# Whole fused kernel, first version: layernorm, two-row attention gate, fp16-split FFN with sparsemax LoRA, hand-placed semaphores on five engines

A Trainium2 kernel in raw Bass, reviewed for correctness before it was run.

## The reference

~~~python
import numpy as np
import jax
import jax.numpy as jnp
def _softmax(x, axis=-1):
    return jax.nn.softmax(x, axis=axis)
def _gelu(x):
    return jax.nn.gelu(x, approximate=True)
def _silu(x):
    return jax.nn.silu(x)
def _sigmoid(x):
    return jax.nn.sigmoid(x)
def _layernorm(x, axis=-1, eps=1e-05):
    m = jnp.mean(x, axis=axis, keepdims=True)
    v = jnp.var(x, axis=axis, keepdims=True)
    return (x - m) / jnp.sqrt(v + eps)
def _scatter_add(tgt, idx, src, axis=0):
    return tgt.at[idx].add(src)
def _segment_sum(src, seg, n):
    return jax.ops.segment_sum(src, seg, n)
kernel_name = 'mk_recurrent_d1_jaxref_r2_e43003'
def setup_inputs(seed: int=0):
    np.random.seed(seed)
    _w = jnp.asarray
    def _L0_attn_setup():
        import jax, jax.numpy as jnp
        import numpy as np
        B, C, L = (64, 256, 2048)
        key = jax.random.key(seed)
        x = jax.random.normal(key, (B, C, L), dtype=jnp.float32)
        return {'x': x}
    _L0_attn_in = _L0_attn_setup()
    def _L0_ffn_setup():
        import jax, jax.numpy as jnp
        import numpy as np
        def sparsemax(z):
            E = z.shape[-1]
            z_sorted = -jnp.sort(-z, axis=-1)
            z_cum = jnp.cumsum(z_sorted, axis=-1)
            k = jnp.arange(1, E + 1, dtype=z.dtype)
            support = 1.0 + k * z_sorted > z_cum
            k_z = jnp.sum(support, axis=-1, keepdims=True)
            tau_sum = jnp.take_along_axis(z_cum, k_z.astype(jnp.int32) - 1, axis=-1)
            tau = (tau_sum - 1.0) / k_z.astype(z.dtype)
            return jnp.maximum(z - tau, 0.0)
        key = jax.random.key(seed)
        ks = jax.random.split(key, 6)
        B, S, D_IN, D_OUT, E, R = (8, 1024, 2048, 2048, 8, 16)
        x = jax.random.normal(ks[0], (B, S, D_IN), dtype=jnp.float32)
        W_base = jax.random.normal(ks[1], (D_OUT, D_IN), dtype=jnp.float32) * D_IN ** (-0.5)
        b_base = jax.random.normal(ks[2], (D_OUT,), dtype=jnp.float32) * 0.01
        W_router = jax.random.normal(ks[3], (E, D_IN), dtype=jnp.float32) * D_IN ** (-0.5)
        b_router = jnp.zeros((E,), dtype=jnp.float32)
        lora_A = jax.random.normal(ks[4], (E, D_IN, R), dtype=jnp.float32) * D_IN ** (-0.5)
        lora_B = jnp.zeros((E, R, D_OUT), dtype=jnp.float32)
        return {'x': x, 'W_base': W_base, 'b_base': b_base, 'W_router': W_router, 'b_router': b_router, 'lora_A': lora_A, 'lora_B': lora_B}
    _L0_ffn_in = _L0_ffn_setup()
    _d = {'L0_attn_x': _L0_attn_in['x'], 'L0_ffn_W_base': _L0_ffn_in['W_base'], 'L0_ffn_b_base': _L0_ffn_in['b_base'], 'L0_ffn_W_router': _L0_ffn_in['W_router'], 'L0_ffn_b_router': _L0_ffn_in['b_router'], 'L0_ffn_lora_A': _L0_ffn_in['lora_A'], 'L0_ffn_lora_B': _L0_ffn_in['lora_B']}
    _x0 = _d['L0_attn_x']
    _d['L0_attn_x'] = jax.random.normal(jax.random.fold_in(jax.random.key(seed), 1), (2, 2048, 2048), dtype=_x0.dtype)
    del _x0
    return _d
def reference(L0_attn_x, L0_ffn_W_base, L0_ffn_b_base, L0_ffn_W_router, L0_ffn_b_router, L0_ffn_lora_A, L0_ffn_lora_B):
    def _L0_attn_ref(x):
        import jax, jax.numpy as jnp
        import numpy as np
        B, C, L = (64, 256, 2048)
        b, c, l = x.shape
        q = jnp.transpose(x, (2, 0, 1))
        scale = jnp.asarray(c, x.dtype) ** 0.5
        scores = jnp.einsum('lnc,lmc->lnm', q, q) / scale
        prob = jax.nn.softmax(scores, axis=-1)
        msg = jnp.einsum('lnm,lmc->lnc', prob, q)
        return x + jnp.transpose(msg, (1, 2, 0))
    def _L0_ffn_ref(x, W_base, b_base, W_router, b_router, lora_A, lora_B):
        import jax, jax.numpy as jnp
        import numpy as np
        def sparsemax(z):
            E = z.shape[-1]
            z_sorted = -jnp.sort(-z, axis=-1)
            z_cum = jnp.cumsum(z_sorted, axis=-1)
            k = jnp.arange(1, E + 1, dtype=z.dtype)
            support = 1.0 + k * z_sorted > z_cum
            k_z = jnp.sum(support, axis=-1, keepdims=True)
            tau_sum = jnp.take_along_axis(z_cum, k_z.astype(jnp.int32) - 1, axis=-1)
            tau = (tau_sum - 1.0) / k_z.astype(z.dtype)
            return jnp.maximum(z - tau, 0.0)
        base_out = jnp.einsum('bsd,od->bso', x, W_base) + b_base
        logits = jnp.einsum('bsd,ed->bse', x, W_router) + b_router
        weights = sparsemax(logits)
        h = jnp.einsum('bsd,edr->bser', x, lora_A)
        expert_out = jnp.einsum('bser,bse,ero->bso', h, weights, lora_B)
        return base_out + expert_out
    x = L0_attn_x
    xn = _layernorm(x, axis=-1)
    s = _L0_attn_ref(xn)
    g = _silu(_L0_ffn_ref(xn, L0_ffn_W_base, L0_ffn_b_base, L0_ffn_W_router, L0_ffn_b_router, L0_ffn_lora_A, L0_ffn_lora_B))
    x = x + s * g
    return x
_drawn_inputs = setup_inputs
def setup_inputs(seed=0):
    import zlib
    import numpy as np
    out = dict(_drawn_inputs(seed))
    spreads = {'L0_ffn_b_router': (0.0, 0.658), 'L0_ffn_lora_B': (0.0, 0.1)}
    factors = {'L0_ffn_b_base': 8.0}
    for name, (base, spread) in spreads.items():
        noise = np.random.default_rng([zlib.crc32(name.encode()), seed]).standard_normal(out[name].shape)
        drawn = base * np.exp(spread * noise) if base else spread * noise
        out[name] = jnp.asarray(drawn.astype(out[name].dtype))
    for name, factor in factors.items():
        out[name] = (out[name] * factor).astype(out[name].dtype)
    return out
~~~

## The kernel

A first version; none has passed the check yet.

The kernel keeps the base weight resident in SBUF as scaled fp16 hi/lo pairs and streams normalized row tiles through the PE, with LoRA and router columns in an augmented operand. While the first eight tiles run, it gathers layernorm statistics and the column sums that reduce the two-way softmax to a sigmoid row per batch entry, and parks those tiles' gates in DRAM. A second loop then computes the remaining tiles and finishes all output units. Staging space in `work` is reused from phase to phase, ordered by counted semaphores.

~~~python
def build(nc, x, W, b_base, Wr, b_router, lora_A, lora_B, out, g_dram):
    from contextlib import ExitStack
    import concourse.bass as bass
    from concourse import mybir
    F32, F16, BF16, U32 = mybir.dt.float32, mybir.dt.float16, mybir.dt.bfloat16, mybir.dt.uint32
    ALU = mybir.AluOpType
    ACT = mybir.ActivationFunctionType
    AX = mybir.AxisListType
    ds = bass.ds
    P = 128
    _, C, L = x.shape
    O = W.shape[0]
    E, _, R = lora_A.shape
    ER = E * R
    KB = L // P
    CH = 512
    NQ = L // CH
    BPQ = CH // P
    HALF = KB // 2
    PAIRS = C // P
    AUG = ER + E
    XS = 2.0 ** 8
    EPS = 1e-5
    EXP = 1 << 23
    B_PAIRS = 4
    B_STATS = PAIRS // B_PAIRS
    D_STEPS = B_PAIRS
    D_PAIRS = (PAIRS - B_PAIRS) // D_STEPS
    B_TILES = 2 * B_PAIRS
    WT = O // P
    IT_R, IT_A, IT_AT = WT, WT + 1, WT + 2
    ITEMS = WT + 3
    W_GROUPS = 4 * WT + 8
    ZG = W_GROUPS + 8
    PX = 8
    xr = x.rearrange("b c l -> (b c) l")
    outr = out.rearrange("b c l -> (b c) l")
    with ExitStack() as ctx:
        def sb(name, shape, dt):
            return ctx.enter_context(nc.sbuf_tensor(name, shape, dt))
        def sem(name):
            return ctx.enter_context(nc.semaphore(name))
        w_hi = sb("w_hi", [P, KB, O], F16)
        w_lo = sb("w_lo", [P, KB, O], F16)
        a_hi = sb("a_hi", [P, KB, AUG], F16)
        a_lo = sb("a_lo", [P, KB, AUG], F16)
        b_lora = sb("b_lora", [ER, O], F32)
        unscale = sb("unscale", [P, O], BF16)
        bias = sb("bias", [P, O], F32)
        unscale_aug = sb("unscale_aug", [P, AUG], F32)
        bias_r = sb("bias_r", [P, E], F32)
        xt_hi = sb("xt_hi", [P, 2, KB, P], F16)
        xt_lo = sb("xt_lo", [P, 2, KB, P], F16)
        xc = sb("xc", [P, 2, CH], F32)
        zs = sb("zs", [P, 2, CH], F32)
        ident = sb("ident", [P, P], F32)
        mean = sb("mean", [P, 2, PAIRS + 1], F32)
        rs = sb("rs", [P, 2, PAIRS + 1], F32)
        rstd = sb("rstd", [P, 2, PAIRS + 1], F32)
        nmr = sb("nmr", [P, 2, PAIRS + 1], F32)
        bn = sb("bn", [P, 2, NQ, 6], F32)
        mv = sb("mv", [P, 2, 2], F32)
        vare = sb("vare", [P, 2], F32)
        std = sb("std", [P, 2], F32)
        r2 = sb("r2", [P, 2], F32)
        l1 = sb("l1", [P, ITEMS], F32)
        eb = sb("eb", [P, ITEMS], U32)
        sc = sb("sc", [P, ITEMS], U32)
        us = sb("us", [P, ITEMS], U32)
        isc = sb("isc", [P, ITEMS], F32)
        kio = sb("kio", [P, E], F32)
        one8 = sb("one8", [P, E], F32)
        haug = sb("haug", [P, AUG], F32)
        hw = sb("hw", [P, ER], F32)
        hwT = sb("hwT", [ER, P], F32)
        sp_z = sb("sp_z", [P, E], F32)
        sp_s = sb("sp_s", [P, E], F32)
        sp_c = sb("sp_c", [P, E], F32)
        sp_k = sb("sp_k", [P, E], F32)
        sp_u = sb("sp_u", [P, E], F32)
        sp_v = sb("sp_v", [P, E], F32)
        sp_w = sb("sp_w", [P, E], F32)
        sp_n = sb("sp_n", [P, 4], F32)
        work = sb("work", [P, 4 * L + 1024], F32)
        stage = [work[:, (2 + k) % 4 * L:((2 + k) % 4 + 1) * L] for k in range(4)]
        a_grouped = stage[(WT - 1) % 4]
        diag = [work[:, 4 * L + k * CH:4 * L + (k + 1) * CH] for k in range(2)]
        acc = [work[:, n * L:(n + 1) * L] for n in range(2)]
        xp = [work[:, (2 + n) * L:(3 + n) * L] for n in range(2)]
        dtmp = work[:, 4 * L:4 * L + 1024]
        prow = xp
        xa = [work[:, k * CH:(k + 1) * CH] for k in range(2)]
        xo = [work[:, (2 + k) * CH:(3 + k) * CH] for k in range(2)]
        na = [work[:, (4 + k) * CH:(5 + k) * CH] for k in range(2)]
        gx = [work[:, (6 + k) * CH:(7 + k) * CH] for k in range(2)]
        ones = sb("ones", [P, P], F32)
        zb = [ctx.enter_context(nc.psum_tensor(f"zb{k}", [P, CH], F32)) for k in range(4)]
        tp = [ctx.enter_context(nc.psum_tensor(f"tp{k}", [P, CH], F32)) for k in range(2)]
        hb = ctx.enter_context(nc.psum_tensor("hb", [P, CH], F32))
        hwb = ctx.enter_context(nc.psum_tensor("hwb", [P, CH], F32))
        s_const = sem("s_const")
        s_ident = sem("s_ident")
        s_x0 = sem("s_x0")
        s_item = [sem(f"s_item{k}") for k in range(4)]
        s_l1 = sem("s_l1")
        s_scaled = sem("s_scaled")
        s_wtp = sem("s_wtp")
        s_whi = sem("s_whi")
        s_itdone = sem("s_itdone")
        s_diag = sem("s_diag")
        s_at = sem("s_at")
        s_zused = sem("s_zused")
        s_aug = sem("s_aug")
        s_augu = sem("s_augu")
        s_var = sem("s_var")
        s_std = sem("s_std")
        s_rstd = sem("s_rstd")
        s_xc = [sem(f"s_xc{k}") for k in range(2)]
        s_xn = sem("s_xn")
        s_tp = sem("s_tp")
        s_hi = sem("s_hi")
        s_lo = sem("s_lo")
        s_h = sem("s_h")
        s_hw = sem("s_hw")
        s_hwtp = sem("s_hwtp")
        s_hwT = sem("s_hwT")
        s_z = sem("s_z")
        s_zb = sem("s_zb")
        s_g = sem("s_g")
        s_gst = [sem(f"s_gst{k}") for k in range(2)]
        s_xp = sem("s_xp")
        s_xnp = sem("s_xnp")
        s_acc = sem("s_acc")
        s_d = sem("s_d")
        s_e = sem("s_e")
        s_fin = sem("s_fin")
        s_fl = [sem(f"s_fl{k}") for k in range(2)]
        s_nrm = sem("s_nrm")
        s_out = [sem(f"s_out{k}") for k in range(2)]
        TILES_D = 2 * D_PAIRS
        early = [("early", n, q) for n in range(2) for q in range(NQ)]
        units, before_lo, at_end = [], {}, {}
        per_tile = {}
        for t in range(TILES_D):
            k = min(2, len(early)) if t < TILES_D else 0
            first = [early.pop(0)] if early else []
            second = [early.pop(0)] if early and t < 2 else []
            per_tile[t] = []
            for group in (first, [("tile", t, 0)], [("tile", t, 1)], second + [("tile", t, 2)], [("tile", t, 3)]):
                numbered = [(len(units) + m, u) for m, u in enumerate(group)]
                units += group
                per_tile[t].append(numbered)
        assert not early and len(units) == TILES_D * NQ + 2 * NQ
        UNITS = len(units)
        load_count, total = [], [0, 0]
        for k, u in enumerate(units):
            total[k % 2] += 48 if u[0] == "early" else 32
            load_count.append(total[k % 2])
        fin0 = 2
        def tile_of(i, t):
            return B_TILES + TILES_D * i + t, B_PAIRS + D_PAIRS * i + t // 2, t % 2
        def next_of(j, n):
            return (j, 1) if n == 0 else (j + 1, 0)
        def rows(n, j):
            return ds(j * P + n * C, P)
        def cols(q):
            return slice(q * CH, (q + 1) * CH)
        def unit_place(i, u):
            kind, t, q = u
            if kind == "early":
                return t, i, q, None
            T, j, n = tile_of(i, t)
            return n, j, q, T
        block = ctx.enter_context(nc.Block())
        @block.sync
        def _(sp):
            for n in range(2):
                sp.dma_start(stage[2 + n], xr[rows(n, 0), :]).then_inc(s_x0, 16)
            for m in range(IT_AT):
                if m in (2, 3):
                    sp.wait_ge(s_var, 1)
                if m >= 4:
                    sp.wait_ge(s_itdone, m - 3)
                if m < WT:
                    sp.dma_start(stage[m % 4], W[m * P:(m + 1) * P, :]).then_inc(s_item[m % 4], 16)
                elif m == IT_R:
                    sp.dma_start(stage[m % 4][0:E, :], Wr).then_inc(s_item[m % 4], 16)
                else:
                    sp.dma_start(stage[m % 4].rearrange("p (e v) -> p e v", e=E),
                                 lora_A.rearrange("e (p k) r -> p e (k r)", p=P)).then_inc(s_item[m % 4], 16)
                if m == 3:
                    sp.dma_start(b_lora[:, :], lora_B.rearrange("e r o -> (e r) o")).then_inc(s_const, 16)
                    sp.dma_start(bias[:, :], b_base.rearrange("(a o) -> a o", a=1).to_broadcast([P, O]))\
                        .then_inc(s_const, 16)
                    sp.dma_start(bias_r[:, :], b_router.rearrange("(a e) -> a e", a=1).to_broadcast([P, E]))\
                        .then_inc(s_const, 16)
            def load_chunk(T, j, n, q):
                if T is not None:
                    sp.wait_ge(s_tp, 4 * T + q - 1)
                sp.dma_start(xc[:, q % 2, :], xr[rows(n, j), cols(q)]).then_inc(s_xc[q % 2], 16)
            load_chunk(None, 0, 0, 0)
            load_chunk(None, 0, 0, 1)
            load_chunk(0, 0, 0, 2)
            load_chunk(0, 0, 0, 3)
            def load_pair(p):
                sp.wait_ge(s_acc, p)
                for n in range(2):
                    sp.dma_start(xp[n], xr[rows(n, p), :]).then_inc(s_xp, 16)
            sp.wait_ge(s_zused, ZG)
            sp.wait_ge(s_augu, 2)
            with sp.Fori(0, B_PAIRS) as i:
                for n in range(2):
                    T = 2 * i + n
                    nj, nn = next_of(i, n)
                    load_chunk(T + 1, nj, nn, 0)
                    load_chunk(T + 1, nj, nn, 1)
                    load_pair(B_STATS * i + 2 * n)
                    load_chunk(T + 1, nj, nn, 2)
                    load_chunk(T + 1, nj, nn, 3)
                    load_pair(B_STATS * i + 2 * n + 1)
            for k in range(2):
                sp.wait_ge(s_gst[k], 16 * B_TILES * 2)
            def load_unit(i, k):
                n, j, q, _ = unit_place(i, units[k])
                sp.wait_ge(s_fin, UNITS * i + k + 1)
                b = k % 2
                sp.dma_start(xa[b], xr[rows(n, j), cols(q)]).then_inc(s_fl[b], 16)
                sp.dma_start(xo[b], xr[rows(1 - n, j), cols(q)]).then_inc(s_fl[b], 16)
                if units[k][0] == "early":
                    sp.dma_start(gx[b], g_dram[rows(n, j) if n == 0 else ds(j * P + B_PAIRS * P, P), cols(q)])\
                        .then_inc(s_fl[b], 16)
            def store_unit(i, k):
                n, j, q, _ = unit_place(i, units[k])
                sp.wait_ge(s_fin, fin0 + UNITS * i + k + 1)
                sp.dma_start(outr[rows(n, j), cols(q)], na[k % 2]).then_inc(s_out[k % 2], 16)
                if k + 2 < UNITS:
                    load_unit(i, k + 2)
            with sp.Fori(0, D_STEPS) as i:
                load_unit(i, 0)
                load_unit(i, 1)
                for t in range(TILES_D):
                    T, j, n = tile_of(i, t)
                    nj, nn = next_of(j, n)
                    g0, g1, g2, g3, g4 = per_tile[t]
                    for q in range(2):
                        sp.wait_ge(s_tp, PX + 4 * (T + 1) + q - 1)
                        sp.dma_start(xc[:, q, :], xr[rows(nn, nj), cols(q)]).then_inc(s_xc[q], 16)
                    for k, _u in g0:
                        store_unit(i, k)
                    for q in range(2, 4):
                        sp.wait_ge(s_tp, PX + 4 * (T + 1) + q - 1)
                        sp.dma_start(xc[:, q % 2, :], xr[rows(nn, nj), cols(q)]).then_inc(s_xc[q % 2], 16)
                    for g in (g1, g2, g3, g4):
                        for k, _u in g:
                            store_unit(i, k)
            for k in range(2):
                sp.wait_ge(s_out[k], 16 * D_STEPS * UNITS // 2)
        @block.gpsimd
        def _(pool):
            nc.gpsimd.memset(ident[:, :], 0.0).then_inc(s_ident, 1)
            nc.gpsimd.memset(ones[:, :], 1.0).then_inc(s_ident, 1)
            nc.gpsimd.memset(one8[:, :], 1.0).then_inc(s_ident, 1)
            for e in range(E):
                nc.gpsimd.memset(kio[:, e:e + 1], float(e + 1)).then_inc(s_ident, 1)
            for tab in (mean, rs):
                nc.gpsimd.memset(tab[:, :, :], 0.0).then_inc(s_ident, 1)
            pool.wait_ge(s_ident, 5 + E)
            nc.gpsimd.affine_select(out=ident[:, :], in_=ident[:, :], compare_op=ALU.not_equal, fill=1.0,
                                    base=0, pattern=[[-1, P]], channel_multiplier=1).then_inc(s_ident, 1)
        IDENT = 6 + E
        def w_dst(parts, m, q):
            if m < WT:
                return parts[0][:, 4 * q:4 * q + 4, m * P:(m + 1) * P]
            return parts[1][:, 4 * q:4 * q + 4, 0:ER]
        def group_of(m):
            return 4 * m if m < IT_R else 4 * (m - 1)
        @block.scalar
        def _(act):
            junk = zs[:, :, :].rearrange("p a b -> p (a b)").bitcast(BF16)
            def row_sums(m):
                np_ = E if m == IT_R else P
                if m < IT_AT:
                    act.wait_ge(s_item[m % 4], 16 * (m // 4 + 1))
                else:
                    act.wait_ge(s_at, 1)
                act.drain()
                nc.scalar.activation(junk[0:np_, :], stage[m % 4][0:np_, :], ACT.Abs,
                                     accum_out=l1[0:np_, m:m + 1]).then_inc(s_l1, 1)
            def root():
                nc.scalar.activation(std[:, :], vare[:, :], ACT.Sqrt).then_inc(s_std, 1)
            act.wait_ge(s_var, 1)
            root()
            row_sums(0)
            for m in range(ITEMS):
                nxt = m + 1
                if nxt < IT_A:
                    row_sums(nxt)
                if m == IT_R:
                    act.wait_ge(s_aug, 1)
                    nc.scalar.activation(a_hi[:, :, ER:AUG], hb[:, 0:P].rearrange("p (k e) -> p k e", e=E),
                                         ACT.Copy).then_inc(s_whi, 1)
                elif m == IT_A:
                    row_sums(IT_AT)
                else:
                    for q in range(4):
                        g = group_of(m) + q
                        act.wait_ge(s_wtp, g + 1)
                        nc.scalar.activation(w_dst((w_hi, a_hi), m, q),
                                             zb[g % 4][:, :].rearrange("p (k o) -> p k o", k=4),
                                             ACT.Copy).then_inc(s_whi, 1)
            def hi_part(T, n, q, px):
                act.wait_ge(s_tp, px + 4 * T + q + 1)
                if q == 0 and not isinstance(T, int):
                    act.wait_ge(s_z, 4 * (T - 1))
                nc.scalar.activation(xt_hi[:, n, 4 * q:4 * q + 4, :],
                                     tp[q % 2][:, :].rearrange("p (k r) -> p k r", k=4),
                                     ACT.Copy).then_inc(s_hi, 1)
            for q in range(4):
                hi_part(0, 0, q, 0)
            def hwT_out(T):
                act.wait_ge(s_hwtp, T + 1)
                act.wait_ge(s_z, 4 * T)
                nc.scalar.activation(hwT[:, :], hwb[0:ER, 0:P], ACT.Copy).then_inc(s_hwT, 1)
            def silu(T, q):
                act.wait_ge(s_zb, 4 * T + q + 1)
                nc.scalar.activation(zs[:, q % 2, :], zs[:, q % 2, :], ACT.Silu).then_inc(s_g, 1)
            def store_g(T, n, j, q):
                act.wait_ge(s_g, 4 * T + q + 1)
                act.dma_start(g_dram[ds(j * P + n * B_PAIRS * P, P), cols(q)], zs[:, q % 2, :])\
                    .then_inc(s_gst[q % 2], 16)
            def pair_root(p):
                act.wait_ge(s_var, p + 2)
                root()
            def pair_norm(p):
                act.wait_ge(s_rstd, p + 2)
                for n in range(2):
                    nc.scalar.activation(xp[n], xp[n], ACT.Identity, scale=r2[:, n:n + 1],
                                         bias=std[:, n:n + 1]).then_inc(s_xnp, 1)
            with act.Fori(0, B_PAIRS) as i:
                for n in range(2):
                    T = 2 * i + n
                    p = B_STATS * i + 2 * n
                    pair_root(p)
                    pair_norm(p)
                    hi_part(T + 1, 1 - n, 0, 0)
                    hwT_out(T)
                    hi_part(T + 1, 1 - n, 1, 0)
                    silu(T, 0)
                    silu(T, 1)
                    store_g(T, n, i, 0)
                    store_g(T, n, i, 1)
                    pair_root(p + 1)
                    pair_norm(p + 1)
                    hi_part(T + 1, 1 - n, 2, 0)
                    silu(T, 2)
                    store_g(T, n, i, 2)
                    hi_part(T + 1, 1 - n, 3, 0)
                    silu(T, 3)
                    store_g(T, n, i, 3)
            for n in range(2):
                act.wait_ge(s_d, n + 1)
                nc.scalar.activation(acc[0], acc[0], ACT.Exp).then_inc(s_e, 1)
                nc.scalar.activation(acc[1], acc[1], ACT.Exp).then_inc(s_e, 1)
            def norm_unit(i, k):
                n, j, q, _ = unit_place(i, units[k])
                b = k % 2
                act.wait_ge(s_fl[b], total[b] * i + load_count[k])
                act.wait_ge(s_out[b], 16 * (UNITS // 2 * i + k // 2))
                act.wait_ge(s_rstd, PAIRS + 1)
                nc.scalar.activation(na[b], xa[b], ACT.Identity, scale=rstd[:, n, ds(j, 1)],
                                     bias=nmr[:, n, ds(j, 1)])
                nc.scalar.activation(xo[b], xo[b], ACT.Identity, scale=rstd[:, 1 - n, ds(j, 1)],
                                     bias=nmr[:, 1 - n, ds(j, 1)]).then_inc(s_nrm, 1)
            with act.Fori(0, D_STEPS) as i:
                for t in range(TILES_D):
                    T, j, n = tile_of(i, t)
                    g0, g1, g2, g3, g4 = per_tile[t]
                    for k, _u in g0:
                        norm_unit(i, k)
                    hi_part(T + 1, 1 - n, 0, PX)
                    hwT_out(T)
                    hi_part(T + 1, 1 - n, 1, PX)
                    silu(T, 0)
                    silu(T, 1)
                    for k, _u in g1:
                        norm_unit(i, k)
                    hi_part(T + 1, 1 - n, 2, PX)
                    for k, _u in g2:
                        norm_unit(i, k)
                    silu(T, 2)
                    hi_part(T + 1, 1 - n, 3, PX)
                    for k, _u in g3:
                        norm_unit(i, k)
                    silu(T, 3)
                    for k, _u in g4:
                        norm_unit(i, k)
        @block.vector
        def _(dve):
            v = nc.vector
            def row_stats(src):
                for n in range(2):
                    for q in range(NQ):
                        v.bn_stats(bn[:, n, q, :], src[n][:, cols(q)])
                dve.drain()
                for n in range(2):
                    v.bn_aggr(mv[:, n, :], bn[:, n, :, :])
                dve.drain()
                v.tensor_scalar(vare[:, :], mv[:, :, 1], EPS, None, ALU.add).then_inc(s_var, 1)
            def row_tables(j, count):
                dve.wait_ge(s_std, count)
                v.reciprocal(r2[:, :], std[:, :])
                dve.drain()
                v.scalar_tensor_tensor(out=std[:, :], in0=mv[:, :, 0], scalar=-1.0, in1=r2[:, :],
                                       op0=ALU.mult, op1=ALU.mult)
                v.tensor_copy(mean[:, :, ds(j, 1)].rearrange("p n a -> p (n a)"), mv[:, :, 0])
                v.tensor_scalar(rs[:, :, ds(j, 1)].rearrange("p n a -> p (n a)"), r2[:, :], XS, None, ALU.mult)
                v.tensor_copy(rstd[:, :, ds(j, 1)].rearrange("p n a -> p (n a)"), r2[:, :])
                dve.drain()
                v.tensor_copy(nmr[:, :, ds(j, 1)].rearrange("p n a -> p (n a)"), std[:, :]).then_inc(s_rstd, 1)
            dve.wait_ge(s_x0, 32)
            row_stats([stage[2], stage[3]])
            dve.wait_ge(s_ident, IDENT)
            row_tables(0, 1)
            def scale_item(m):
                np_ = E if m == IT_R else P
                one = slice(m, m + 1)
                dve.wait_ge(s_l1, (m if m < IT_A else m - 1) + 1)
                v.tensor_scalar(l1[0:np_, one], l1[0:np_, one], 2.0 ** -100, None, ALU.max)
                dve.drain()
                v.tensor_scalar(eb[0:np_, one], l1[0:np_, one].bitcast(U32), 0xFF * EXP, None, ALU.bitwise_and)
                dve.drain()
                v.tensor_scalar(sc[0:np_, one], eb[0:np_, one], -1.0, float((2 * 127 + 14) * EXP), ALU.mult, ALU.add)
                v.tensor_scalar(us[0:np_, one], eb[0:np_, one], float(-(14 + 8) * EXP), None, ALU.add)
                dve.drain()
                v.tensor_scalar(isc[0:np_, one], sc[0:np_, one].bitcast(F32), XS, None, ALU.mult)
                v.tensor_scalar(stage[m % 4][0:np_, :], stage[m % 4][0:np_, :], sc[0:np_, one].bitcast(F32), None,
                                ALU.mult).then_inc(s_scaled, 1)
            scale_item(0)
            hi_seen = 0
            for m in range(ITEMS):
                if m + 1 < IT_A:
                    scale_item(m + 1)
                elif m + 1 == IT_A:
                    dve.wait_ge(s_item[IT_A % 4], 16 * (IT_A // 4 + 1))
                    dve.wait_ge(s_itdone, WT)
                    v.tensor_copy(a_grouped.rearrange("p (k e r) -> p k e r", k=KB, e=E),
                                  stage[IT_A % 4].rearrange("p (e k r) -> p k e r", e=E, k=KB)).then_inc(s_scaled, 1)
                if m == IT_R:
                    hi_seen += 1
                    dve.wait_ge(s_whi, hi_seen)
                    v.tensor_tensor(a_lo[:, :, ER:AUG], hb[:, 0:P].rearrange("p (k e) -> p k e", e=E),
                                    a_hi[:, :, ER:AUG], ALU.subtract).then_inc(s_augu, 1)
                elif m == IT_A:
                    at = stage[IT_AT % 4].rearrange("a (p k) -> a k p", k=KB)
                    dve.wait_ge(s_itdone, IT_AT - 3)
                    for q in range(4):
                        g = group_of(m) + q
                        dve.wait_ge(s_wtp, g + 1)
                        v.tensor_copy(at[:, 4 * q:4 * q + 4, :],
                                      zb[g % 4][:, :].rearrange("p (k o) -> p k o", k=4)).then_inc(s_zused, 1)
                    dve.drain()
                    v.memset(sp_n[:, :], 0.0).then_inc(s_at, 1)
                    scale_item(IT_AT)
                else:
                    for q in range(4):
                        g = group_of(m) + q
                        hi_seen += 1
                        dve.wait_ge(s_whi, hi_seen)
                        v.tensor_tensor(w_dst((w_lo, a_lo), m, q), zb[g % 4][:, :].rearrange("p (k o) -> p k o", k=4),
                                        w_dst((w_hi, a_hi), m, q), ALU.subtract).then_inc(s_zused, 1)
            def build_diag(slot, columns, built):
                if built >= 2:
                    dve.wait_ge(s_zused, W_GROUPS + built - 1)
                for a, (col, np_) in enumerate(columns):
                    v.tensor_scalar(slot[0:np_, a * P:a * P + np_], ident[0:np_, 0:np_], col, None, ALU.mult)
                dve.drain()
                v.memset(sp_n[:, :], 0.0).then_inc(s_diag, 1)
            def read_row(r):
                dve.wait_ge(s_wtp, W_GROUPS + r + 1)
                if r < 4:
                    v.tensor_copy(unscale[:, cols(r)], zb[r][:, :]).then_inc(s_zused, 1)
                else:
                    v.tensor_tensor(b_lora[:, cols(r - 4)], b_lora[:, cols(r - 4)], zb[r - 4][:, :], ALU.mult)\
                        .then_inc(s_zused, 1)
            dve.drain()
            dve.wait_ge(s_const, 48)
            for r in range(8):
                table = us[:, :].bitcast(F32) if r < 4 else isc[:, :]
                build_diag(diag[r % 2], [(table[:, 4 * (r % 4) + a:4 * (r % 4) + a + 1], P) for a in range(4)], r)
                if r:
                    read_row(r - 1)
            read_row(7)
            build_diag(diag[0], [(us[:, IT_AT:IT_AT + 1].bitcast(F32), P), (us[0:E, IT_R:IT_R + 1].bitcast(F32), E)], 0)
            dve.wait_ge(s_aug, 2)
            v.tensor_copy(unscale_aug[:, :], hb[:, 0:AUG]).then_inc(s_augu, 1)
            def norm_chunk(T, j, n, q):
                dve.wait_ge(s_xc[q % 2], 16 * (2 * T + q // 2 + 1))
                v.tensor_scalar(xc[:, q % 2, :], xc[:, q % 2, :], mean[:, n, ds(j, 1)], rs[:, n, ds(j, 1)],
                                ALU.subtract, ALU.mult).then_inc(s_xn, 1)
            def lo_part(T, n, q):
                dve.wait_ge(s_hi, 4 * T + q + 1)
                v.tensor_tensor(xt_lo[:, n, 4 * q:4 * q + 4, :], tp[q % 2][:, :].rearrange("p (k r) -> p k r", k=4),
                                xt_hi[:, n, 4 * q:4 * q + 4, :], ALU.subtract).then_inc(s_lo, 1)
            dve.drain()
            norm_chunk(0, 0, 0, 0)
            norm_chunk(0, 0, 0, 1)
            for q in range(4):
                lo_part(0, 0, q)
                if q < 2:
                    norm_chunk(0, 0, 0, q + 2)
            def mix_h(T):
                dve.wait_ge(s_h, T + 1)
                dve.wait_ge(s_hwtp, T)
                v.tensor_tensor(haug[:, :], hb[:, 0:AUG], unscale_aug[:, :], ALU.mult)
                dve.drain()
                v.tensor_tensor(sp_z[:, :], haug[:, ER:AUG], bias_r[:, :], ALU.add)
                dve.drain()
                v.max(sp_s[:, :], sp_z[:, :])
                dve.drain()
                v.tensor_tensor_scan(sp_c[:, :], one8[:, :], sp_s[:, :], 0.0, ALU.mult, ALU.add)
                v.tensor_tensor(sp_k[:, :], sp_s[:, :], kio[:, :], ALU.mult)
                dve.drain()
                v.scalar_tensor_tensor(out=sp_u[:, :], in0=sp_k[:, :], scalar=1.0, in1=sp_c[:, :],
                                       op0=ALU.add, op1=ALU.is_gt, accum_out=sp_n[:, 0:1])
                dve.drain()
                v.scalar_tensor_tensor(out=sp_v[:, :], in0=sp_s[:, :], scalar=1.0, in1=sp_u[:, :],
                                       op0=ALU.mult, op1=ALU.mult, accum_out=sp_n[:, 1:2])
                v.reciprocal(sp_n[:, 2:3], sp_n[:, 0:1])
                dve.drain()
                v.tensor_scalar(sp_n[:, 3:4], sp_n[:, 1:2], -1.0, sp_n[:, 2:3], ALU.add, ALU.mult)
                dve.drain()
                v.tensor_scalar(sp_w[:, :], sp_z[:, :], sp_n[:, 3:4], 0.0, ALU.subtract, ALU.max)
                dve.drain()
                v.tensor_tensor(hw[:, :].rearrange("p (e r) -> p e r", e=E),
                                haug[:, 0:ER].rearrange("p (e r) -> p e r", e=E),
                                sp_w[:, :].rearrange("p (e a) -> p e a", a=1).to_broadcast([P, E, R]),
                                ALU.mult).then_inc(s_hw, 1)
            def z_out(T, qs):
                for q in qs:
                    dve.wait_ge(s_z, 4 * T + q + 1)
                    v.tensor_tensor(zs[:, q % 2, :], zb[q][:, :], unscale[:, cols(q)], ALU.mult).then_inc(s_zused, 1)
                dve.drain()
                for q in qs:
                    v.tensor_tensor(zs[:, q % 2, :], zs[:, q % 2, :], bias[:, cols(q)], ALU.add).then_inc(s_zb, 1)
            def g_stored(T, q):
                dve.wait_ge(s_gst[q % 2], 16 * (2 * T + q // 2))
            v.memset(acc[0], 0.0)
            v.memset(acc[1], 0.0)
            dve.drain()
            def pair_stats(p):
                dve.wait_ge(s_xp, 32 * p + 32)
                row_stats(xp)
                row_tables(p, p + 2)
            def pair_sums(p, half):
                part = slice(half * 1024, half * 1024 + 1024)
                if half == 0:
                    dve.wait_ge(s_xnp, 2 * p + 2)
                v.tensor_tensor(dtmp, xp[1][:, part], xp[0][:, part], ALU.subtract)
                dve.drain()
                v.tensor_tensor(xp[0][:, part], xp[0][:, part], dtmp, ALU.mult)
                v.tensor_tensor(xp[1][:, part], xp[1][:, part], dtmp, ALU.mult)
                dve.drain()
                v.tensor_tensor(acc[0][:, part], acc[0][:, part], xp[0][:, part], ALU.add)
                last = v.tensor_tensor(acc[1][:, part], acc[1][:, part], xp[1][:, part], ALU.subtract)
                if half == 1:
                    dve.drain()
                    v.memset(sp_v[:, :], 0.0).then_inc(s_acc, 1)
            with dve.Fori(0, B_PAIRS) as i:
                for n in range(2):
                    T = 2 * i + n
                    nj, nn = next_of(i, n)
                    p = B_STATS * i + 2 * n
                    mix_h(T)
                    norm_chunk(T + 1, nj, nn, 0)
                    norm_chunk(T + 1, nj, nn, 1)
                    pair_stats(p)
                    pair_sums(p, 0)
                    lo_part(T + 1, nn, 0)
                    norm_chunk(T + 1, nj, nn, 2)
                    pair_sums(p, 1)
                    lo_part(T + 1, nn, 1)
                    norm_chunk(T + 1, nj, nn, 3)
                    g_stored(T, 0)
                    g_stored(T, 1)
                    z_out(T, (0, 1))
                    pair_stats(p + 1)
                    pair_sums(p + 1, 0)
                    lo_part(T + 1, nn, 2)
                    g_stored(T, 2)
                    z_out(T, (2,))
                    lo_part(T + 1, nn, 3)
                    pair_sums(p + 1, 1)
                    g_stored(T, 3)
                    z_out(T, (3,))
            for k in range(2 * NQ):
                dve.wait_ge(s_tp, 4 * (B_TILES + 1) + k + 1)
                v.tensor_scalar(prow[k // NQ][:, cols(k % NQ)], tp[k % 2][:, :], float(C) ** -0.5, None, ALU.mult)\
                    .then_inc(s_lo, 1)
            dve.drain()
            for n in range(2):
                v.tensor_scalar(acc[0], prow[n], 0.0, -1.0, ALU.max, ALU.mult)
                dve.drain()
                v.tensor_tensor(acc[1], prow[n], acc[0], ALU.add).then_inc(s_d, 1)
                dve.wait_ge(s_e, 2 * n + 2)
                v.tensor_tensor(acc[0], acc[0], acc[1], ALU.add)
                dve.drain()
                v.reciprocal(acc[0], acc[0])
                dve.drain()
                v.tensor_tensor(prow[n], acc[0], acc[1], ALU.mult).then_inc(s_fin, 1)
            dve.drain()
            def finish(i, k):
                kind, _t, _q = units[k]
                n, j, q, T = unit_place(i, units[k])
                b = k % 2
                dve.wait_ge(s_nrm, UNITS * i + k + 1)
                v.tensor_tensor(xo[b], xo[b], na[b], ALU.subtract)
                dve.drain()
                v.tensor_tensor(xo[b], xo[b], prow[n][:, cols(q)], ALU.mult)
                dve.drain()
                v.scalar_tensor_tensor(out=na[b], in0=na[b], scalar=2.0, in1=xo[b], op0=ALU.mult, op1=ALU.add)
                dve.drain()
                if kind == "tile":
                    dve.wait_ge(s_g, 4 * T + q + 1)
                v.tensor_tensor(na[b], na[b], gx[b] if kind == "early" else zs[:, q % 2, :], ALU.mult)
                dve.drain()
                v.tensor_tensor(na[b], na[b], xa[b], ALU.add).then_inc(s_fin, 1)
            with dve.Fori(0, D_STEPS) as i:
                for t in range(TILES_D):
                    T, j, n = tile_of(i, t)
                    nj, nn = next_of(j, n)
                    g0, g1, g2, g3, g4 = per_tile[t]
                    mix_h(T)
                    norm_chunk(T + 1, nj, nn, 0)
                    norm_chunk(T + 1, nj, nn, 1)
                    for k, _u in g0:
                        finish(i, k)
                    lo_part(T + 1, nn, 0)
                    norm_chunk(T + 1, nj, nn, 2)
                    lo_part(T + 1, nn, 1)
                    norm_chunk(T + 1, nj, nn, 3)
                    z_out(T, (0, 1))
                    for k, _u in g1:
                        finish(i, k)
                    lo_part(T + 1, nn, 2)
                    z_out(T, (2,))
                    for k, _u in g2:
                        finish(i, k)
                    lo_part(T + 1, nn, 3)
                    z_out(T, (3,))
                    for k, _u in g3:
                        finish(i, k)
                    for k, _u in g4:
                        finish(i, k)
        @block.tensor
        def _(pe):
            mm = nc.tensor.matmul
            pe.wait_ge(s_ident, IDENT)
            for m in range(ITEMS):
                pe.wait_ge(s_scaled, m + 1)
                if m == IT_R:
                    for k in range(KB):
                        last = nc.tensor.transpose(hb[:, k * E:(k + 1) * E], stage[m % 4][0:E, k * P:(k + 1) * P],
                                                   ident[0:E, 0:E])
                    last.then_inc(s_aug, 1)
                else:
                    for q in range(4):
                        g = group_of(m) + q
                        if g >= 4:
                            pe.wait_ge(s_zused, g - 3)
                        for a in range(4):
                            k = 4 * q + a
                            src = (a_grouped if m == IT_A else stage[m % 4])[:, k * P:(k + 1) * P]
                            last = nc.tensor.transpose(zb[g % 4][:, a * P:(a + 1) * P], src, ident[:, :])
                        last.then_inc(s_wtp, 1)
                pe.drain()
                nc.tensor.nop().then_inc(s_itdone, 1)
            for r in range(8):
                pe.wait_ge(s_diag, r + 1)
                pe.wait_ge(s_zused, W_GROUPS + r - 3)
                mm(zb[r % 4][:, :], ones[:, :], diag[r % 2], start=True, stop=True).then_inc(s_wtp, 1)
            pe.wait_ge(s_diag, 9)
            pe.wait_ge(s_augu, 1)
            mm(hb[:, 0:ER], ones[:, :], diag[0][:, 0:ER], start=True, stop=True)
            mm(hb[:, ER:AUG], ones[0:E, :], diag[0][0:E, P:P + E], start=True, stop=True).then_inc(s_aug, 1)
            def transpose_chunk(T, q, px):
                pe.wait_ge(s_xn, 4 * T + q + 1)
                if not (isinstance(T, int) and 4 * T + q < 2):
                    pe.wait_ge(s_lo, px + 4 * T + q - 1)
                for a in range(4):
                    last = nc.tensor.transpose(tp[q % 2][:, a * P:(a + 1) * P], xc[:, q % 2, a * P:(a + 1) * P],
                                               ident[:, :])
                last.then_inc(s_tp, 1)
            def passes(n, k):
                return ((xt_hi[:, n, k, :], 0), (xt_hi[:, n, k, :], 1), (xt_lo[:, n, k, :], 0))
            def base(T, n, c, ks):
                if ks[0] == 0:
                    pe.wait_ge(s_zused, ZG + 4 * T + c - 3)
                for k in ks:
                    for a, (lhs, w) in enumerate(passes(n, k)):
                        mm(zb[c][:, :], lhs, (w_hi, w_lo)[w][:, k, cols(c)], start=(k == 0 and a == 0), stop=False)
            def lora(T, c):
                mm(zb[c][:, :], hwT[:, :], b_lora[:, cols(c)], start=False, stop=True).then_inc(s_z, 1)
            def tile(T, n, px):
                pe.wait_ge(s_lo, px + 4 * T + 4)
                pe.wait_ge(s_hw, T)
                for k in range(KB):
                    for a, (lhs, w) in enumerate(passes(n, k)):
                        last = mm(hb[:, 0:AUG], lhs, (a_hi, a_lo)[w][:, k, :], start=(k == 0 and a == 0),
                                  stop=(k == KB - 1 and a == 2))
                last.then_inc(s_h, 1)
                base(T, n, 0, range(KB))
                transpose_chunk(T + 1, 0, px)
                pe.wait_ge(s_hw, T + 1)
                pe.wait_ge(s_hwT, T)
                nc.tensor.transpose(hwb[0:ER, 0:P], hw[:, :], ident[:, :]).then_inc(s_hwtp, 1)
                base(T, n, 1, range(KB))
                transpose_chunk(T + 1, 1, px)
                pe.wait_ge(s_hwT, T + 1)
                lora(T, 0)
                lora(T, 1)
                base(T, n, 2, range(KB))
                transpose_chunk(T + 1, 2, px)
                lora(T, 2)
                base(T, n, 3, range(0, HALF))
                transpose_chunk(T + 1, 3, px)
                base(T, n, 3, range(HALF, KB))
                lora(T, 3)
            for q in range(4):
                transpose_chunk(0, q, 0)
            pe.wait_ge(s_augu, 2)
            with pe.Fori(0, B_PAIRS) as i:
                for n in range(2):
                    tile(2 * i + n, n, 0)
            pe.wait_ge(s_acc, PAIRS)
            for k in range(2 * NQ):
                pe.wait_ge(s_lo, 4 * (B_TILES + 1) + k - 1)
                mm(tp[k % 2][:, :], ones[:, :], acc[k // NQ][:, cols(k % NQ)], start=True, stop=True).then_inc(s_tp, 1)
            with pe.Fori(0, D_STEPS) as i:
                for t in range(TILES_D):
                    T, _j, n = tile_of(i, t)
                    tile(T, n, PX)
def kernel(L0_attn_x, L0_ffn_W_base, L0_ffn_b_base, L0_ffn_W_router, L0_ffn_b_router, L0_ffn_lora_A, L0_ffn_lora_B):
    import numpy as np
    import concourse.bacc as bacc
    from concourse import mybir
    from concourse.bass_utils import run_bass_kernel_spmd
    nc = bacc.Bacc("TRN2", target_bir_lowering=False, num_devices=1, dynamic_dma_scratch_size=1024)
    ins = {
        "in_x": L0_attn_x, "in_w_base": L0_ffn_W_base, "in_b_base": L0_ffn_b_base, "in_w_router": L0_ffn_W_router,
        "in_b_router": L0_ffn_b_router, "in_lora_a": L0_ffn_lora_A, "in_lora_b": L0_ffn_lora_B,
    }
    ins = {k: np.ascontiguousarray(a) for k, a in ins.items()}
    args = [nc.dram_tensor(k, a.shape, mybir.dt.from_np(a.dtype), kind="ExternalInput").ap() for k, a in ins.items()]
    shape = ins["in_x"].shape
    out = nc.dram_tensor("out_0", shape, mybir.dt.float32, kind="ExternalOutput").ap()
    g_dram = nc.dram_tensor("g_early", (shape[1] // 2, shape[2]), mybir.dt.float32, kind="Internal").ap()
    build(nc, *args, out, g_dram)
    r = run_bass_kernel_spmd(nc, [ins], core_ids=[0])
    return r.results[0]["out_0"]
~~~

## The check

The check is the build for the chip, then a run in the instruction-level simulator with its race detector on. The run must end, and the outputs must be finite and agree with the reference within bounds. The ways it can end:

A. it passes
B. a data race: two accesses to the same memory (SBUF, PSUM or DRAM) that nothing orders, a PSUM bank conflict among them
C. a semaphore race: a wait that different increments can meet, or an increment or clear that is not ordered with a wait and can change what the wait sees
D. deadlock or hang: instructions wait on each other for ever, whether the build finds the cycle, the simulator stops, or the run times out
E. NaN or inf turns up in an output or on the way
F. wrong values: finite, but they differ from the reference by more than the check allows
G. a read of memory that was never written or still holds another tile's data, or an access out of bounds
H. the build refuses the kernel: no space, an operand or instruction that the hardware rules do not allow, or a check of the builder such as low-precision accumulation
I. the chip stops the program with an error

## The review, before the run

Constants: PAIRS 16, B_TILES 8, TILES_D 6, D_STEPS 4, UNITS 32, W_GROUPS 72, ZG 80, PX 8.

**Space.** SBUF sums to about 226.6 KB per partition against 224 KiB less the 1 KiB scratch, so it is tight but fits. PSUM uses exactly eight banks.

**Weight preparation.**
- `s_zused` reaches 64+4+4 = 72, then 80 after the eight diag rows.
- `s_wtp` reaches 72, then 80. `s_whi` is 69 on both sides. `s_scaled` is 19 and `s_l1` is 18.
- Stage slot m is reloaded only after `s_itdone` ≥ m-3. `a_grouped` (stage[3]) waits for `s_itdone` ≥ 16.
- Exponent arithmetic on U32 uses small multiples of 2^23, exact in fp32.

**First loop.**
- `xc` reuse: chunk c waits `s_tp` ≥ c-1. `tp` reuse waits the `s_lo` of chunk c-2.
- `zb[c]` waits ZG+4T+c-3. `hb` is guarded by `s_hw`, `hwb` by `s_hwT`, `hwT` by `s_z` ≥ 4T.
- `xt_hi` for T+1 waits `s_z` ≥ 4T, so tile T-1 is finished.
- Statistics: `s_var`, `s_std` and `s_rstd` all equal p+2 after pair p.
- `zs` stores: 2T (+1) per slot, one in flight, 256 at the end.
- Walking SP, ACT, DVE and PE through one tile shows no cycle.

**Transition sums.** `s_tp` and `s_lo` both go from 36 to 44, which matches PX = 8. `prow` overlays `xp` after its last reader.

**Numerics.** The sigmoid form, sparsemax prefix sum, unscale by powers of two and zero tables at index 16 agree with the reference. The meaning of `accum_out` as a sum is taken on trust.

**Handover to the second loop: least trust.** `xa`, `xo`, `na` and `gx` occupy `work[:, 0:4096]`, exactly `acc[0]` and `acc[1]`. The sigmoid block uses both `acc` tensors for n = 0 and again for n = 1. Each pass ends with `v.tensor_tensor(prow[n], acc[0], acc[1], ALU.mult).then_inc(s_fin, 1)`, hence `fin0 = 2`.

`load_unit` waits `sp.wait_ge(s_fin, UNITS * i + k + 1)`. For global unit g this is fin0 + g - 1, meaning units through g-2 are finished. That is correct for g ≥ 1.

For g = 0 the value is 1, which the first `prow` alone satisfies. SP's preceding `s_gst` waits were met long before, so SP sits at this wait and goes as soon as `s_fin` is 1.

It then loads three chunks:
- `xa[0]` = work[0:512], inside `acc[0]`.
- `xo[0]` = work[1024:1536], inside `acc[0]`.
- `gx[0]` = work[3072:3584], inside `acc[1]`, because unit 0 is an early unit.

Meanwhile DVE starts n = 1 with `v.tensor_scalar(acc[0], prow[n], 0.0, -1.0, ALU.max, ALU.mult)`. ACT then runs Exp in place on both halves, and DVE runs the add, the reciprocal and the final product.

No semaphore orders these accesses against the three DMAs. By the DMA page of the Trainium skill, a DMA has a fixed cost of about 2 µs. The n = 1 pass is several 2048-column instructions, so the writes land inside it. Part of `prow[1]` and unit 0's operands would be damaged as well, but the unordered accesses come first. Unit 1 waits for 2 and is safe.

**Second loop.**
- `s_fl` and `s_out` counts match; UNITS is even, and the final wait is 1024 per slot.
- `g_dram` reads follow the 256 waits.
- `zs` reuse after the first loop is ordered through `s_gst`, `s_fl` and `s_nrm`.
- A lesser doubt: in `norm_unit` the `na[b]` activation carries no increment. DVE relies on the later `xo[b]` increment and on in-order ACT completion.

**Semaphore races.** Each compute semaphore has one incrementing engine, and DMA waits take the full count issued. None found.

Chances: A 6%, B 77%, C 2%, D 3%, E 1%, F 4%, G 1%, H 5%, I 1%.
Forecast: B.

## The result

The version failed with a data race.

~~~text
RaceCondition: Single-core race (core 0)
WRITE(work) without proper synchronization with prior op READ(work) which is DVE instruction #939, but this WRITE is only synchronized with DVE instructions through #938.
Prior Instruction I-2720 : DVE TensorTensor out=[dt.float32@work_set+4096:[[9216, 128], [1, 2048]]] in=[dt.float32@work_set:[[9216, 128], [1, 2048]], dt.float32@work_set+2048:[[9216, 128], [1, 2048]]] op=AluOpType.mult  update:S[s_fin]++1
Current Instruction I-2721 : DVE TensorScalarPtr out=[dt.float32@work_set:[[9216, 128], [1, 2048]]] in=[dt.float32@work_set+6144:[[9216, 128], [1, 2048]], 0, -1] op0=AluOpType.max reverse0=False op1=AluOpType.mult reverse1=False apply_transpose=False is_tensor_scalar_addr=False is_scalar_tensor_tensor=False is_tensor_tensor_scan=False negate_second_output=False 
~~~

## The repair

A later version passed the same check. Against the failing version:

~~~diff
--- before.py
+++ after.py
@@ -58,6 +58,7 @@
         rs = sb("rs", [P, 2, PAIRS + 1], F32)
         rstd = sb("rstd", [P, 2, PAIRS + 1], F32)
         nmr = sb("nmr", [P, 2, PAIRS + 1], F32)
+        pair_tab = sb("pair_tab", [P, 2, 2, 2], F32)
         bn = sb("bn", [P, 2, NQ, 6], F32)
         mv = sb("mv", [P, 2, 2], F32)
         vare = sb("vare", [P, 2], F32)
@@ -366,14 +367,21 @@
                 b = k % 2
                 act.wait_ge(s_fl[b], total[b] * i + load_count[k])
                 act.wait_ge(s_out[b], 16 * (UNITS // 2 * i + k // 2))
-                act.wait_ge(s_rstd, PAIRS + 1)
-                nc.scalar.activation(na[b], xa[b], ACT.Identity, scale=rstd[:, n, ds(j, 1)],
-                                     bias=nmr[:, n, ds(j, 1)])
-                nc.scalar.activation(xo[b], xo[b], ACT.Identity, scale=rstd[:, 1 - n, ds(j, 1)],
-                                     bias=nmr[:, 1 - n, ds(j, 1)]).then_inc(s_nrm, 1)
+                f = pair_tab[:, 0 if units[k][0] == "early" else 1]
+                nc.scalar.activation(na[b], xa[b], ACT.Identity, scale=f[:, 0, n:n + 1], bias=f[:, 1, n:n + 1])
+                nc.scalar.activation(xo[b], xo[b], ACT.Identity, scale=f[:, 0, 1 - n:2 - n],
+                                     bias=f[:, 1, 1 - n:2 - n]).then_inc(s_nrm, 1)
+            def pair_columns(slot, j):
+                act.drain()
+                nc.scalar.copy(pair_tab[:, slot, 0, :], rstd[:, :, ds(j, 1)].rearrange("p n a -> p (n a)"))
+                nc.scalar.copy(pair_tab[:, slot, 1, :], nmr[:, :, ds(j, 1)].rearrange("p n a -> p (n a)"))
+                act.drain()
             with act.Fori(0, D_STEPS) as i:
+                pair_columns(0, i)
                 for t in range(TILES_D):
                     T, j, n = tile_of(i, t)
+                    if n == 0:
+                        pair_columns(1, j)
                     g0, g1, g2, g3, g4 = per_tile[t]
                     for k, _u in g0:
                         norm_unit(i, k)
@@ -606,8 +614,10 @@
                 dve.drain()
                 v.reciprocal(acc[0], acc[0])
                 dve.drain()
-                v.tensor_tensor(prow[n], acc[0], acc[1], ALU.mult).then_inc(s_fin, 1)
-            dve.drain()
+                last = v.tensor_tensor(prow[n], acc[0], acc[1], ALU.mult)
+                if n == 1:
+                    last.then_inc(s_fin, fin0)
+                dve.drain()
             def finish(i, k):
                 kind, _t, _q = units[k]
                 n, j, q, T = unit_place(i, units[k])
~~~

## Which parts matter

Each of these was run through the same check:

- only the part of the repair at lines 61 to 61 (from `bn = sb("bn", [P, 2, NQ, 6], F32)`) of the failing version: failed with a data race, as before
- only the part of the repair at lines 609 to 610 (from `v.tensor_tensor(prow[n], acc[0], acc[1], ALU.mult).then_inc(s_fin, 1)`) of the failing version: passed the check

## Why

The fault is in the DVE block that turns the column sums into the two rows `prow[0]` and `prow[1]`. The block is a Python loop over `n`, so both passes are emitted one after the other. They share the scratch tensors `acc[0]` and `acc[1]`.

A pass begins with `v.tensor_scalar(acc[0], prow[n], 0.0, -1.0, ALU.max, ALU.mult)`. It ends with `v.tensor_tensor(prow[n], acc[0], acc[1], ALU.mult).then_inc(s_fin, 1)`. The closing `dve.drain()` is indented outside the loop, so it runs only once, after `n = 1`.

The offsets in the message identify the pair. With L = 2048, `acc[0]` is `work` at 0, `acc[1]` at 2048, `prow[0]` at 4096 and `prow[1]` at 6144. I-2720 reads 0 and 2048 and writes 4096, so it is the product that ends pass `n = 0`. I-2721 reads 6144 and writes 0, so it is the first instruction of pass `n = 1`.

I-2721 overwrites `acc[0]` while I-2720, DVE instruction #939, may still be reading it. The last drain before them stands between the reciprocal and the product, which fits the tool's "only synchronized with DVE instructions through #938". The next wait, on `s_e`, comes after I-2721. Program order on DVE does not satisfy the detector for this pair, so it reports a write after a read.

The same line carries a second hazard, which no message above reports. The first `s_fin` increment comes at the end of pass 0. SP's `sp.wait_ge(s_fin, UNITS * i + k + 1)` for the first unit asks for 1. It can therefore load `xa[0]`, `xo[0]` and `gx[0]` into `acc[0]` and `acc[1]` while pass 1 uses them.

The last hunk of the repair, at lines 609 to 610, passed the check alone.
- It moves `dve.drain()` into the loop. I-2720 must then finish before the next pass writes `acc[0]`. This orders the reported pair, so it is a cure and not a way to silence the detector.
- It raises `s_fin` by `fin0` = 2 only when `n == 1`. SP's first wait for 1 can then be met only after both rows are done, which closes the second hazard. Later thresholds do not move, because `s_fin` still enters the unit loop at 2.

The `pair_tab` allocation alone failed as before, which is expected, since nothing reads or writes it by itself. The `norm_unit` and `pair_columns` changes were not run alone. The check passed without them, so they are not needed for it, and why they were made is not shown.

The drain and the `s_fin` change were only run together. By the message, the drain is what removes the reported pair. Whether the drain alone would have passed, or whether the detector would then have stopped on SP's loads, is not run.

## On a chip

Nothing shown settles whether the reported pair would do harm: the page "VectorE: DVE Perf Modes" of the Trainium skill says that a Vector instruction which is not held may start before the earlier one has finished and measures stale same-engine reads after writes, but no write after a read. The early loads on `s_fin` ≥ 1 could do harm by the code, because DMA writes into `acc[0]` and `acc[1]` during pass 1 could spoil `prow[1]` or the first unit's operands; not run.

## The review in hindsight

The letter was right and the review pointed at the right block, but the pair it named is not the one that stopped the run. It said that "The sigmoid block uses both `acc` tensors for n = 0 and again for n = 1" and quoted the product line. It then asked only what `s_fin` releases on SP. The same reuse on DVE itself was never asked about.

The review's words "the unordered accesses come first" rightly put a race ahead of damaged values, but the accesses meant were SP's loads, and an earlier pair stopped the run. Two things in the code show the earlier one. Every other dependent step in that block is separated by `dve.drain()` or a wait. The closing drain's indentation puts it after the loop, so nothing stands between the product of pass 0 and the first write of pass 1.

The finding about SP holds as a reading of the code, and the repaired increment closes it as well. Its step "SP's preceding `s_gst` waits were met long before" is a timing claim given without an estimate, but the missing order does not depend on it.

## What to carry to other kernels

When a hand-synchronized loop is unrolled and reuses scratch, check the seam between trips: the last reader of one trip against the first writer of the next, even on the same engine. A drain indented outside the loop gives no order between one trip and the next. When one counter both marks partial progress and releases a buffer to another engine, compute the very first wait with real numbers, because it may be met one stage early.
